# A change to a kernel

A Trainium2 kernel in raw Bass. Each change is traced through the code before it is run; then its result is given, and at the end why.

## The inputs

From the reference program:

~~~python
kernel_name = 'mk_flamingo_gated_d2_seqx_r8_eec3c5'
~~~

The reference program's inputs, by name, type and shape:

~~~text
x: float32 [64, 64, 256]
ctx_2048: float32 [64, 64, 256]
mask_BxSx4224_bf0: bool [64, 64, 528]
g_xattn: float32 [2]
g_ffn: float32 [2]
L0_xattn_wq: float32 [256, 256]
L0_xattn_wk: float32 [256, 256]
L0_xattn_wv: float32 [256, 256]
L0_xattn_wo: float32 [256, 256]
L0_ffn_w1: float32 [682, 256]
L0_ffn_w3: float32 [682, 256]
L0_ffn_w2: float32 [256, 682]
L1_xattn_w: float32 [256]
L1_xattn_u: float32 [256]
L1_ffn_router_w: float32 [256, 8]
L1_ffn_shared_gate: float32 [256, 256]
L1_ffn_shared_up: float32 [256, 256]
L1_ffn_shared_down: float32 [256, 256]
L1_ffn_w_gate: float32 [8, 256, 128]
L1_ffn_w_up: float32 [8, 256, 128]
L1_ffn_w_down: float32 [8, 128, 256]
~~~

## The kernel

This version passes the check below. Parts that the changes do not touch are left out, as marked.

~~~python
from contextlib import ExitStack
import concourse.bass as bass
from concourse import mybir
ALU = mybir.AluOpType
ACT = mybir.ActivationFunctionType
AX = mybir.AxisListType
F32 = mybir.dt.float32
F32R = mybir.dt.float32r
P = 128
EPS = 1e-5
NEG = -1e38
TRANSIT = [
# ... lines 13 to 19 stand in the diff
CHUNKS = [("M", c) for c in range(10)] + [("A", c) for c in range(6)]
SUMS = [("M", "y"), ("A", "y")]
# ... lines 22 to 25 left out
        self.on = {s: not fixed or 0 <= i - lag < blocks for s, lag in LAG.items()}
# ... lines 27 to 29 left out
        self.last = fixed and i == blocks + 1
    def count(self, stage, per, k):
        if self.fixed:
            return (self.i - LAG[stage]) * per + k
        return self.i * per + (k - LAG[stage] * per)
    def shared(self, order, name, bank=None):
# ... lines 36 to 51 left out
def build(nc, x, ctx_in, g_xattn, g_ffn, wqT, wkT, wvT, woT, w1T, w3T, w2T, decay, bonus, router,
          s_gate, s_up, s_down, e_gate, e_up, e_down, out, comb_dram):
    B, S, D = x.shape
    HID = w1T.shape[1]
    E, _, F = e_gate.shape
    NT = 4
    TOK = NT * P
    NB = B * S // TOK
    NS = TOK // S
    KH = D // P
    HC = -(-HID // P)
    HR = HID - (HC - 1) * P
    HALF = P // 2
# ... lines 65 to 74 left out
    with ExitStack() as stack:
        def sb(name, shape, dt=F32):
            return stack.enter_context(nc.sbuf_tensor(name, shape, dt))
        def sem(name):
            return stack.enter_context(nc.semaphore(name))
# ... lines 80 to 82 left out
        sums = [stack.enter_context(nc.psum_tensor(f"sums{n}", [P, TOK], F32)) for n in range(2)]
        qkv_h = sb("qkv_h", [P, 3, KH, D], F32R)
        qkv_l = sb("qkv_l", [P, 3, KH, D], F32R)
        wo = sb("wo", [P, KH, D])
        w13 = sb("w13", [P, 2, KH, HC * P], F32R)
        w2 = sb("w2", [P, HC, D], F32R)
        gate_h = sb("gate_h", [P, KH, MC, P], F32R)
        gate_l = sb("gate_l", [P, KH, MC, P], F32R)
        up_h = sb("up_h", [P, KH, MC, P], F32R)
# ... lines 92 to 99 stand in the diff
        minus_one = sb("minus_one", [P, NT])
        eps_row = sb("eps_row", [P, NT])
        before = sb("before", [P, E, E])
# ... lines 103 to 140 left out
        wk = sb("wk", [P, KH * 7 * wide])
# ... lines 142 to 149 left out
        def flat(h, c):
            return wk_parts[:, h, c, :]
        def seqs(h, c, first):
            return flat(h, c).rearrange("p (b s) -> p b s", b=NS)[:, :, first:first + S]
        OMAX, A2, E2, EV, DELTA, EA, EE = range(7)
        late = sb("late", [P, 3 * NT * D])
        x3, out_row = (late[:, n * NT * D:(n + 1) * NT * D].rearrange("p (t d) -> p t d", t=NT) for n in range(2))
        comb_sb = late[:, 2 * NT * D:].rearrange("p (a n) -> p a n", a=2)
# ... lines 158 to 173 stand in the diff
        consts_in, wo_in, route_in = sem("consts_in"), sem("wo_in"), sem("route_in")
        qkv_in = [sem(f"{name}_in") for name in ("wq", "wk", "wv")]
        tern_in, gate_in, up_in, down_in = sem("tern_in"), sem("gate_in"), sem("up_in"), sem("down_in")
        ident_zero, consts_set, gains_set, scan_zero, scan_set = (
            sem("ident_zero"), sem("consts_set"), sem("gains_set"), sem("scan_zero"), sem("scan_set"))
# ... lines 179 to 184 stand in the diff
        bn_done = {"A": sem("bn_done_a"), "W": sem("bn_done_w")}
        bn_seen = sem("bn_seen")
        mv_done = {"A": sem("mv_done_a"), "W": sem("mv_done_w")}
        var_done = {"A": sem("var_done_a"), "W": sem("var_done_w")}
        rstd_done = {"A": sem("rstd_done_a"), "W": sem("rstd_done_w")}
        shift_done = {"A": sem("shift_done_a"), "W": sem("shift_done_w")}
        z_done = {"A": sem("z_done_a"), "W": sem("z_done_w")}
        za_h_set, zm_h_set, smax_set, nsmax_set, rinv_set, rgain_set, vw_set = (
            sem("za_h_set"), sem("zm_h_set"), sem("smax_set"), sem("nsmax_set"), sem("rinv_set"), sem("rgain_set"), sem("vw_set"))
        omax_set, a2arg_set, e2arg_set, delta_set, clamp_set = (
            sem("omax_set"), sem("a2arg_set"), sem("e2arg_set"), sem("delta_set"), sem("clamp_set"))
        a2_set, e2_set, ea_set, ee_set, ev_set, scans_done, eev_set = (
            sem("a2_set"), sem("e2_set"), sem("ea_set"), sem("ee_set"), sem("ev_set"), sem("scans_done"), sem("eev_set"))
        ap_set, aq_set, num_set, den_set, dinv_set, yw_set = (
            sem("ap_set"), sem("aq_set"), sem("num_set"), sem("den_set"), sem("dinv_set"), sem("yw_set"))
        lmax_set, pexp_set, route_chain, combine_set, combT_out = (
            sem("lmax_set"), sem("pexp_set"), sem("route_chain"), sem("combine_set"), sem("combT_out"))
        rows_kept = sem("rows_kept")
        comb_in = [sem(f"comb_in{n}") for n in range(2)]
        up_full, tanh_done, gated_one, gated, weighted, hid_h_set, hid_l_set, down_done, sums_free = (
            sem("up_full"), sem("tanh_done"), sem("gated_one"), sem("gated"), sem("weighted"), sem("hid_h_set"),
            sem("hid_l_set"), sem("down_done"), sem("sums_free"))
        def bank_of(use):
            return TRANSIT.index(use) % 2
        def wait_full(eng, t, stage, name):
            n = bank_of((stage, name))
            eng.wait_ge(t_full[n], t.shared(TRANSIT, (stage, name), n))
            return transit[n]
        def wait_taken(eng, t, stage, *names, claims=None):
            last = {bank_of((stage, name)): name for name in names}
            for n, name in last.items():
                if claims is None or n != bank_of(claims):
                    eng.wait_ge(t_free[n], t.shared(TRANSIT, (stage, name), n))
        def free_of(stage, name):
            return t_free[bank_of((stage, name))]
        def is_tail(chunk):
            return chunk == ("A", HC - 1)
        def hidden_rows(chunk):
            return HALF if is_tail(chunk) else P
        def chunk_no(t, chunk):
            return t.shared(CHUNKS, chunk)
# ... lines 226 to 246 left out
        raw_qkv = wk[:, 0:n_qkv]
        raw13 = wk[:, n_qkv:n_qkv + n13].rearrange("p (w k e) -> p w k e", w=2, k=KH)
        raw2 = wk[:, n_qkv + n13:n_qkv + n13 + n2].rearrange("p (c e) -> p c e", c=HC)
        raw_gate, raw_up = (wk[:, n_qkv + n * MW:n_qkv + (n + 1) * MW] for n in range(2))
        raw_down = late[:, 0:MW]
        assert MW <= n13 and n_qkv + 2 * MW <= KH * 7 * wide
# ... lines 253 to 262 stand in the diff
        }
# ... lines 264 to 270 stand in the diff
        def _(sp):
            def attention_weights():
                for n, w in enumerate((wqT, wkT, wvT)):
                    sp.dma_start(parts[f"w{'qkv'[n]}"][0].rearrange("p (k e) -> p k e", k=KH),
                                 w.rearrange("(k p) e -> p k e", p=P)).then_inc(qkv_in[n], 16)
            def other_weights():
                sp.dma_start(raw13[:, 0], w1T.rearrange("(k p) e -> p k e", p=P)).then_inc(tern_in, 16)
                sp.dma_start(raw13[:, 1], w3T.rearrange("(k p) e -> p k e", p=P)).then_inc(tern_in, 16)
                full = (HC - 1) * P
                sp.dma_start(raw2[:, 0:HC - 1], w2T[0:full].rearrange("(c p) e -> p c e", p=P)).then_inc(tern_in, 16)
                sp.wait_ge(pads_set, 2)
                sp.dma_start(raw2[0:HR, HC - 1], w2T[full:HID]).then_inc(tern_in, 16)
                sp.dma_start(decay_sb[:], decay.rearrange("(h p) -> p h", p=P), allow_slow_non_contiguous=True).then_inc(consts_in, 16)
                sp.dma_start(bonus_sb[:], bonus.rearrange("(h p) -> p h", p=P), allow_slow_non_contiguous=True).then_inc(consts_in, 16)
# ... lines 285 to 294 stand in the diff
                    for k in range(KH):
                        sp.dma_start(four[:, k, 0:SC], shared[k * P:(k + 1) * P].rearrange("p (c f) -> p c f", f=P)).then_inc(s, 16)
                        sp.dma_start(four[:, k, SC:MC], expert[:, k * P:(k + 1) * P].rearrange("e p f -> p e f")).then_inc(s, 16)
            def turn(t):
                first = t.fixed and t.i == 0
                if first:
                    sp.dma_start(xa[:], x_rows[0]).then_inc(x_in, 16)
                    attention_weights()
                if t.second:
                    sp.wait_ge(low_set, SPLITS["down"])
                    sp.dma_start(attention_rows(t), x_rows[t.i]).then_inc(x_in, 16)
                if t.on["A"]:
                    if not first:
                        sp.wait_ge(rstd_done["A"], t.count("A", 2, 0))
                    sp.dma_start(ctx_row, ctx_rows[t.i]).then_inc(ctx_row_in, 16)
                    sp.dma_start(vals[S:P, :, 0], ctx_seqs[t.i, 0]).then_inc(ctx_val_in, 16)
                    sp.dma_start(vals[0:S, :, 1], ctx_seqs[t.i, 1]).then_inc(ctx_val_in, 16)
                    if not first and not t.second:
                        sp.wait_ge(sums_free, t.before(SUMS))
                        sp.dma_start(xa[:], x_rows[t.i]).then_inc(x_in, 16)
                if first:
                    other_weights()
                if t.on["M"]:
                    wait_taken(sp, t, "M", "combT")
# ... lines 319 to 325 stand in the diff
                        if not t.fixed or n > 2:
                            sp.wait_ge(weighted, n - 2)
                        sp.dma_start(comb_sb[:, c % 2], comb_dram[c - SC].partition_broadcast(P)).then_inc(comb_in[c % 2], 16)
                    sp.wait_ge(sums_free, t.shared(SUMS, ("M", "y")))
                    sp.dma_start(out_rows[t.i - LAG["M"]], out_row[:]).then_inc(out_done, 16)
            turns(sp, turn, turn, turn, turn)
            sp.wait_ge(out_done, 16 * NB)
            sp.wait_ge(combT_out, 16 * NB)
        @block.tensor
        def _(pe):
            pe.wait_ge(consts_set, 2)
            def keep_clock(count):
                for _ in range(count):
                    nc.tensor.matmul(up_ps[1][:, 0:P], ones[:], ones[:], start=True, stop=True)
            def weights_split(name):
                pe.wait_ge(low_set, SPLITS[name])
            def abs_sums():
                pe.wait_ge(abs_set, 4)
                pe.wait_ge(abs_w2_set, 1)
                nc.tensor.matmul(gate_ps[0][:, 0:3], ones[:], abs_sum[:], start=True, stop=True).then_inc(abs_all, 1)
            def claim(t, stage, name):
                n = bank_of((stage, name))
                before_me = t.shared(TRANSIT, (stage, name), n) - 1
                if not t.fixed or before_me > 0:
                    pe.wait_ge(t_free[n], before_me)
                return transit[n], t_full[n]
            def turn_rows(t, stage, name, source, h):
                bank, full = claim(t, stage, name)
# ... lines 354 to 356 left out
            def split_product(o, lhs, rhs, first, final, group=True):
                (lh, ll), (rh, rl) = lhs, rhs
                pairs = [(lh, rh)] + ([(lh, rl)] if rl is not None else []) + ([(ll, rh)] if ll is not None else [])
                for n, (a, b) in enumerate(pairs):
                    last = nc.tensor.matmul(o, a, b, start=first and n == 0, stop=final and n == len(pairs) - 1,
                                            skip_group_check=not group)
                return last
# ... lines 364 to 371 left out
            def q_and_k(t):
                wait_taken(pe, t, "A", "z0T0", "z0T1", claims=("A", "q0"))
                for w, name in enumerate("qk"):
                    if t.fixed and t.i == 0:
                        weights_split(f"w{name}")
                    for m in range(KH):
                        bank, full = claim(t, "A", f"{name}{m}")
# ... lines 379 to 383 left out
            def values(t):
                if t.fixed and t.i == 0:
                    weights_split("wv")
                for pair in range(2):
                    bank, full = claim(t, "A", f"v{pair}")
                    for r in range(2):
                        rows_ = slice((2 * pair + r) * P, (2 * pair + r + 1) * P)
# ... lines 391 to 394 left out
            def scores(t):
                wait_taken(pe, t, "A", "k0", "k1", claims=("A", "scores"))
                bank, full = claim(t, "A", "scores")
# ... lines 398 to 404 left out
            def probs_T(t):
                wait_taken(pe, t, "A", "scores", claims=("A", "pT"))
                bank, full = claim(t, "A", "pT")
# ... lines 408 to 410 left out
            def attend(t):
                wait_taken(pe, t, "A", "v0", "v1", "pT", claims=("A", "oT0"))
                pe.wait_ge(ctx_val_in, t.count("A", 32, 32))
                for h in range(KH):
                    bank, full = claim(t, "A", f"oT{h}")
# ... lines 416 to 420 left out
                    last.then_inc(full, 1)
            def project(t):
                wait_taken(pe, t, "A", "oT0", "oT1", claims=("A", "wo0"))
                if t.fixed and t.i == 0:
                    pe.wait_ge(wo_in, 16)
                for pair in range(2):
                    bank, full = claim(t, "A", f"wo{pair}")
# ... lines 428 to 431 left out
                    last.then_inc(full, 1)
            def y_T(t):
                pe.wait_ge(yw_set, t.count("W", KH, KH))
                for pair in range(2):
                    bank, full = claim(t, "W", f"yT{pair}")
                    for r in range(2):
                        for h in range(KH):
                            last = nc.tensor.transpose(bank[:, r * D + h * P:r * D + (h + 1) * P],
                                                       vw[:, h, (2 * pair + r) * P:(2 * pair + r + 1) * P], ident[:])
                    last.then_inc(full, 1)
# ... lines 442 to 458 stand in the diff
                wait_back(pe, gated, t, chunk, 2)
                if stage == "M":
                    _, z_h, z_l = experts_in(t)
                    for ps, wh, wl in ((gate_ps, gate_h, gate_l), (up_ps, up_h, up_l)):
                        for k in range(KH):
                            last = split_product(ps[pos][:], (wh[:, k, c], wl[:, k, c]), (z_h[:, k], z_l[:, k]),
                                                 k == 0, k == KH - 1)
                else:
# ... lines 467 to 470 left out
                    cols = slice(c * P, (c + 1) * P)
                    for w, ps in enumerate((gate_ps,) if is_tail(chunk) else (gate_ps, up_ps)):
                        for k in range(KH):
                            last = split_product(ps[pos][:], (w13[:, w, k, cols], None), (za_h[:, k], za_l[:, k]),
                                                 k == 0, k == KH - 1)
                last.then_inc(up_full, 1)
# ... lines 477 to 501 stand in the diff
                w, m = t.on["W"], t.on["M"]
                def m_up(*chunks):
                    for c in chunks if m else ():
                        up(t, ("M", c))
# ... lines 506 to 575 left out
                if first:
                    z_T(t1, "A", "z0T", za_row, 1)
# ... lines 578 to 584 stand in the diff
                    up(t, ("A", c))
                    if c >= 2:
                        down(t, ("A", c - 2))
# ... lines 588 to 606 left out
                for c in range(3, HC - 1):
                    f_up(c)
                z_T(t, "W", "z3T", zw_row, 2)
# ... lines 610 to 616 stand in the diff
                    for c in chunks:
                        up(t, ("M", c))
                def m_down(*chunks):
                    for c in chunks:
                        down(t, ("M", c))
# ... lines 622 to 631 left out
                m_down(MC - 3)
                z_T(t, "W", "z3T", zw_row, 2)
# ... lines 634 to 639 stand in the diff
                    if c == 1:
                        combine_T(t)
                    if c >= 3:
                        down(t, ("M", c - 3))
# ... lines 644 to 647 left out
        def _(act):
            def high(name):
                act.wait_ge(*loaded[name])
                raw, high_part, _ = parts[name]
                nc.scalar.activation(high_part, raw, ACT.Copy).then_inc(high_set, 1)
# ... lines 653 to 658 left out
            def high_parts(t, stage, which, dst, done):
                for h in range(KH):
                    bank = wait_full(act, t, stage, f"{which}{h}")
                    nc.scalar.activation(dst[:, h], bank[:], ACT.Copy).then_inc(done, 1)
# ... lines 663 to 698 left out
            def softmax(t):
# ... lines 700 to 704 left out
                last.then_inc(free_of("A", "scores"), 1)
            def probs_T(t):
                bank = wait_full(act, t, "A", "pT")
                nc.scalar.activation(probsT, bank[:], ACT.Copy).then_inc(free_of("A", "pT"), 1)
            def attend(t):
                for h in range(KH):
                    bank = wait_full(act, t, "A", f"oT{h}")
                    nc.scalar.activation(qo[:, h], bank[:], ACT.Copy).then_inc(free_of("A", f"oT{h}"), 1)
            def k_wide(t):
                for h in range(KH):
                    bank = wait_full(act, t, "W", f"z2T{h}")
                    nc.scalar.activation(kw[:, h, :, 1:S1], bank[:].rearrange("p (b s) -> p b s", b=NS), ACT.Copy).then_inc(free_of("W", f"z2T{h}"), 1)
# ... lines 717 to 720 left out
                nc.scalar.activation(seqs(h, E2, 1), seqs(h, E2, 1), ACT.Exp).then_inc(e2_set, 1)
            def readouts(t, h):
# ... lines 723 to 730 stand in the diff
                pos = CHUNKS.index(chunk) % 2
                act.wait_ge(up_full, chunk_no(t, chunk))
                wait_back(act, hid_l_set, t, chunk, 2)
                n = hidden_rows(chunk)
                nc.scalar.activation(act_sb[0:n, pos], gate_ps[pos][0:n], ACT.Tanh,
# ... lines 736 to 742 stand in the diff
                if stage == "M" and c >= SC:
                    act.wait_ge(weighted, scaled_chunk(t, c))
                else:
                    act.wait_ge(gated, chunk_no(t, chunk))
                wait_back(act, down_done, t, chunk, 2)
                n = hidden_rows(chunk)
                nc.scalar.activation(hid_h[0:n, pos], act_sb[0:n, pos], ACT.Copy).then_inc(hid_h_set, 1)
            def turn(t):
# ... lines 751 to 789 left out
                if first:
                    act.wait_ge(tern_in, 64)
                    act.wait_ge(low_set, SPLITS["wv"])
                    nc.scalar.activation(spare2, raw2, ACT.Abs, accum_out=abs_sum[:, 2:3]).then_inc(abs_w2_set, 1)
# ... lines 794 to 797 left out
                m_chunk(5, high=False)
                probs_T(t)
                if w:
# ... lines 801 to 807 stand in the diff
                normalise(t, "A", 2, xa, za_row, rstd_a, shift_a)
                m_chunk(8)
                high_parts(t, "A", "z1T", za_h, za_h_set)
                if first:
                    high("gate")
# ... lines 813 to 827 left out
                    normalise(t1, "A", 1, attention_rows(t1), za_row, rstd_a, shift_a)
                if w:
# ... lines 830 to 835 stand in the diff
                if first:
                    high_parts(t1, "A", "z0T", za_h, za_h_set)
                if w:
                    route(t)
                keep_context(t)
            def second(t):
# ... lines 842 to 858 left out
                for c in range(1, HC):
                    if c == HC - 1:
                        high_parts(t, "W", "z3T", zm_h, zm_h_set)
                    squash(t, ("A", c))
# ... lines 863 to 868 stand in the diff
                keep_context(t)
            def closing(t):
# ... lines 871 to 888 left out
                squash(t, ("M", MC - 1))
                normalise(t, "W", 2, recurrence_out(t)[0], zw_row, rstd_w, shift_w)
# ... lines 891 to 896 stand in the diff
                    squash(t, ("M", c))
                    if c == 1:
# ... lines 899 to 903 left out
        @block.gpsimd
        def _(pool):
# ... lines 906 to 911 stand in the diff
            nc.gpsimd.memset(eps_row[:], EPS)
            nc.gpsimd.memset(ident[:], 0.0).then_inc(ident_zero, 1)
            nc.gpsimd.memset(before[:], 1.0).then_inc(ident_zero, 1)
            pool.wait_ge(ident_zero, 2)
            nc.gpsimd.affine_select(out=before[:], in_=before[:], compare_op=ALU.is_gt, fill=0.0, base=0,
                                    pattern=[[1, E], [-1, E]], channel_multiplier=0).then_inc(consts_set, 1)
            nc.gpsimd.affine_select(out=ident[:], in_=ident[:], compare_op=ALU.not_equal, fill=1.0, base=0,
                                    pattern=[[-1, P]], channel_multiplier=1).then_inc(consts_set, 1)
            def row_factors(t, stage, n, stats, nmean, var, rstd, shift):
                pool.wait_ge(mv_done[stage], t.count(stage, 2, n))
                nc.gpsimd.tensor_tensor(var[:], stats[:, :, 1], eps_row[:], ALU.add).then_inc(var_done[stage], 1)
# ... lines 923 to 926 left out
                nc.gpsimd.tensor_tensor(shift[:], nmean[:], rstd[:], ALU.mult).then_inc(shift_done[stage], 1)
            def inputs(t, h):
                pool.wait_ge(omax_set, t.count("W", KH, h + 1))
                nc.gpsimd.tensor_tensor(seqs(h, E2, 1), kw[:, h, :, 1:S1], seqs(h, OMAX, 1), ALU.subtract).then_inc(e2arg_set, 1)
            def weigh_inputs(t, h):
                pool.wait_ge(e2_set, t.count("W", KH, h + 1))
                pool.wait_ge(vw_set, t.count("W", 1, 1))
                nc.gpsimd.tensor_tensor(seqs(h, EV, 1), seqs(h, E2, 1), vw[:, h].rearrange("p (b s) -> p b s", b=NS),
                                        ALU.mult).then_inc(ev_set, 1)
            def weigh_now(t, h):
                pool.wait_ge(ee_set, t.count("W", KH, h + 1))
                pool.wait_ge(scans_done, t.count("W", 2 * KH, 2 * h + 2))
                nc.gpsimd.tensor_tensor(seqs(h, A2, 1), flat(h, EE)[:, 0:TOK].rearrange("p (b s) -> p b s", b=NS),
# ... lines 940 to 948 stand in the diff
                if c >= SC:
                    pool.wait_ge(gated, chunk_no(t, chunk))
                    pool.wait_ge(comb_in[c % 2], t.count("M", 8 * E, 16 * ((c - SC) // 2 + 1)))
                    nc.gpsimd.tensor_tensor(act_sb[:, pos], act_sb[:, pos], comb_sb[:, pos], ALU.mult).then_inc(weighted, 1)
            def turn(t):
# ... lines 954 to 987 left out
                m_low(7)
                m_weigh(8)
                m_low(8)
                m_weigh(9)
                m_low(9)
                for c in range(HC):
                    if w and c == 2:
                        row_factors(t, "W", 2, mv_w, nmean_w, var_w, rstd_w, shift_w)
                    if t.fixed and t.i == 0 and c == 3:
                        row_factors(Turn(1, NB, True), "A", 1, mv_a, nmean_a, var_a, rstd_a, shift_a)
                    low_hidden(t, ("A", c))
            def second(t):
                row_factors(t, "W", 1, mv_w, nmean_w, var_w, rstd_w, shift_w)
                for step in (inputs, weigh_inputs, weigh_now):
                    for h in range(KH):
                        step(t, h)
                row_factors(t, "A", 2, mv_a, nmean_a, var_a, rstd_a, shift_a)
                for c in range(3):
                    low_hidden(t, ("A", c))
                row_factors(t, "W", 2, mv_w, nmean_w, var_w, rstd_w, shift_w)
                for c in range(3, HC):
                    low_hidden(t, ("A", c))
            def closing(t):
                def m_low(c):
                    low_hidden(t, ("M", c))
                def m_weigh(c):
# ... lines 1014 to 1047 left out
        def _(dve):
            def low(name):
                raw, high_part, low_part = parts[name]
                dve.wait_ge(high_set, SPLITS[name])
                nc.vector.tensor_tensor(low_part, raw, high_part.bitcast(F32), ALU.subtract).then_inc(low_set, 1)
# ... lines 1053 to 1066 left out
            def ternary_scales():
# ... lines 1068 to 1075 left out
                nc.vector.tensor_scalar(s_prod[:, 0:1], scales[:, 0:1], scales[:, 1:2], scales[:, 2:3], ALU.mult, ALU.mult).then_inc(tern_chain, 1)
# ... lines 1077 to 1085 left out
            def absolute_sums():
                dve.wait_ge(tern_in, 64)
                for w, (_, raw, spare) in enumerate(TERNARY[:2]):
                    if w:
                        dve.wait_ge(abs_set, 2 * w)
                    nc.vector.scalar_tensor_tensor(spare, raw, -1.0, raw, ALU.mult, ALU.max).then_inc(abs_set, 1)
                    dve.wait_ge(abs_set, 2 * w + 1)
                    nc.vector.tensor_reduce(abs_sum[:, w:w + 1], spare, AX.XY, ALU.add).then_inc(abs_set, 1)
            def ternary_weights():
                dve.wait_ge(abs_set, 4)
                dve.wait_ge(abs_w2_set, 1)
# ... lines 1097 to 1102 stand in the diff
                        last = nc.vector.scalar_tensor_tensor(place, raw[:, :, part], half_s[:, w:w + 1], below[:, :, part],
                                                              ALU.is_gt, ALU.subtract)
                    last.then_inc(tern_set, 1)
            def statistics(t, stage, n, rows_in, bn, mv):
# ... lines 1107 to 1112 left out
                dve.sem_inc(bn_seen, 1)
# ... lines 1114 to 1116 left out
            def low_parts(t, stage, which, high_part, low_part, done_high, n, per):
                for h in range(KH):
                    bank = wait_full(dve, t, stage, f"{which}{h}")
                    dve.wait_ge(done_high, t.count(stage, per, n + h + 1))
                    nc.vector.tensor_tensor(low_part[:, h], bank[:], high_part[:, h].bitcast(F32),
                                            ALU.subtract).then_inc(free_of(stage, f"{which}{h}"), 1)
            def row_max(t):
                bank = wait_full(dve, t, "A", "scores")
# ... lines 1125 to 1132 left out
            def add_attention(t):
                xa = attention_rows(t)
                dve.wait_ge(rgain_set, t.count("A", 1, 1))
                for pair in range(2):
# ... lines 1137 to 1141 left out
                    last.then_inc(free_of("A", f"wo{pair}"), 1)
            def add_sums(t, stage, gain, rows_in, rows_out):
                dve.wait_ge(down_done, chunk_no(t, (stage, (MC if stage == "M" else HC) - 1)))
# ... lines 1145 to 1153 left out
            def gate(t, chunk):
                pos = CHUNKS.index(chunk) % 2
                n = chunk_no(t, chunk)
                dve.wait_ge(tanh_done, n)
                mine = act_sb[0:hidden_rows(chunk), pos]
                ups = gate_ps[pos][HALF:P] if is_tail(chunk) else up_ps[pos][:]
# ... lines 1160 to 1165 stand in the diff
                    dve.wait_ge(combT_out, t.count("M", 16, 16))
                nc.vector.tensor_tensor_scan(flat(h, OMAX), decay_row[:, h].rearrange("p b s -> p (b s)"),
                                             kw[:, h].rearrange("p b s -> p (b s)"), NEG, ALU.add, ALU.max).then_inc(omax_set, 1)
            def exponents(t, h):
                dve.wait_ge(omax_set, t.count("W", KH, h + 1))
                nc.vector.scalar_tensor_tensor(seqs(h, A2, 1), seqs(h, OMAX, 0), decay_sb[:, h:h + 1], seqs(h, OMAX, 1),
                                               ALU.add, ALU.subtract).then_inc(a2arg_set, 1)
                nc.vector.scalar_tensor_tensor(flat(h, DELTA)[:, 0:TOK].rearrange("p (b s) -> p b s", b=NS), kw[:, h, :, 1:S1],
                                               bonus_sb[:, h:h + 1], seqs(h, OMAX, 0), ALU.add, ALU.subtract).then_inc(delta_set, 1)
            def clamps(t, h):
                dve.wait_ge(delta_set, t.count("W", KH, h + 1))
                nc.vector.tensor_scalar(flat(h, EA)[:, 0:TOK], flat(h, DELTA)[:, 0:TOK], 0.0, None, ALU.max).then_inc(clamp_set, 1)
                nc.vector.tensor_scalar(flat(h, EE)[:, 0:TOK], flat(h, DELTA)[:, 0:TOK], 0.0, None, ALU.min).then_inc(clamp_set, 1)
            def scans(t, h):
                dve.wait_ge(a2_set, t.count("W", KH, h + 1))
                dve.wait_ge(ev_set, t.count("W", KH, h + 1))
                nc.vector.tensor_tensor_scan(flat(h, EV), flat(h, A2), flat(h, EV), 0.0, ALU.mult, ALU.add).then_inc(scans_done, 1)
                nc.vector.tensor_tensor_scan(flat(h, E2), flat(h, A2), flat(h, E2), 0.0, ALU.mult, ALU.add).then_inc(scans_done, 1)
            def in_seqs(part):
                return part[:, 0:TOK].rearrange("p (b s) -> p b s", b=NS)
            def read_states(t, h):
                dve.wait_ge(ea_set, t.count("W", KH, h + 1))
                dve.wait_ge(scans_done, t.count("W", 2 * KH, 2 * h + 2))
                nc.vector.tensor_tensor(in_seqs(flat(h, DELTA)), in_seqs(flat(h, EA)), seqs(h, EV, 0), ALU.mult).then_inc(ap_set, 1)
                nc.vector.tensor_tensor(in_seqs(flat(h, EA)), in_seqs(flat(h, EA)), seqs(h, E2, 0), ALU.mult).then_inc(aq_set, 1)
            def add_now(t, h):
                dve.wait_ge(eev_set, t.count("W", KH, h + 1))
                dve.wait_ge(ap_set, t.count("W", KH, h + 1))
                nc.vector.tensor_tensor(in_seqs(flat(h, DELTA)), in_seqs(flat(h, DELTA)), seqs(h, A2, 1), ALU.add).then_inc(num_set, 1)
                dve.wait_ge(aq_set, t.count("W", KH, h + 1))
                nc.vector.tensor_tensor(flat(h, EE)[:, 0:TOK], flat(h, EA)[:, 0:TOK], flat(h, EE)[:, 0:TOK], ALU.add).then_inc(den_set, 1)
# ... lines 1197 to 1200 left out
            def quotient(t, h):
                dve.wait_ge(dinv_set, t.count("W", 2 * KH, 2 * h + 2))
                dve.wait_ge(num_set, t.count("W", KH, h + 1))
                nc.vector.tensor_tensor(vw[:, h], flat(h, DELTA)[:, 0:TOK], flat(h, EE)[:, 0:TOK], ALU.mult).then_inc(yw_set, 1)
            def add_recurrence(t):
                rows_out = recurrence_out(t)[0]
                for pair in range(2):
                    bank = wait_full(dve, t, "W", f"yT{pair}")
                    two = slice(2 * pair, 2 * pair + 2)
                    last = nc.vector.scalar_tensor_tensor(rows_out[:, two].rearrange("p r d -> p (r d)"), bank[:], gains[:, 1:2],
# ... lines 1211 to 1227 stand in the diff
                nc.vector.tensor_reduce(psum_e[:], pexp[:], AX.X, ALU.add)
                nc.vector.tensor_tensor(beats[:], other, mine, ALU.is_gt)
                chained(nc.vector.tensor_tensor(ties[:], other, mine, ALU.is_equal))
                chained(nc.vector.tensor_tensor(ties[:], ties[:], before[:].unsqueeze(1).broadcast_to([P, NT, E, E]), ALU.mult))
                chained(nc.vector.tensor_tensor(beats[:], beats[:], ties[:], ALU.add))
                nc.vector.reciprocal(pinv[:], psum_e[:])
                chained(nc.vector.tensor_reduce(ranks[:], beats[:], AX.X, ALU.add))
                chained(nc.vector.tensor_scalar(ranks[:], ranks[:], 1.5, None, ALU.is_lt))
# ... lines 1236 to 1242 stand in the diff
                def m_gate(c):
                    if m:
                        gate(t, ("M", c))
# ... lines 1246 to 1286 left out
                    quotient(t, 0)
                add_attention(t)
# ... lines 1289 to 1295 stand in the diff
                    read_states(t, 1)
                    add_now(t, 1)
# ... lines 1298 to 1319 left out
                for c in range(3 if first else 2, HC - 1):
                    gate(t, ("A", c))
# ... lines 1322 to 1327 stand in the diff
                    route(t)
                add_sums(t, "A", gain_f[:, 0:1], xa, x2)
            def second(t):
# ... lines 1331 to 1362 left out
                gate(t, ("A", 2))
                add_recurrence(t)
                wait_taken(dve, t, "W", "yT0", "yT1")
                statistics(t, "W", 2, x2, bn_w, mv_w)
                for c in range(3, HC - 1):
# ... lines 1368 to 1373 stand in the diff
                def m_gate(c):
                    gate(t, ("M", c))
                rows, z_h, z_l = recurrence_out(t)
# ... lines 1377 to 1438 left out
~~~

## The check

Each version is built for the chip and then run in the instruction-level simulator with its race detector on. The run must end, and the outputs must be finite and agree with the reference within bounds. A version can fail by a data race, a semaphore race, a deadlock, NaN or inf, wrong values, a read of memory that it has not written, or a refusal by the build. The simulator fills memory that was never written with NaN and refuses most reads of bytes that still belong to an earlier tile.

## Change 1, to the kernel above

~~~diff
--- before.py
+++ after.py
@@ -13,7 +13,7 @@
     ("A", "ctxT0"), ("A", "ctxT1"), ("M", "combT"), ("W", "z2T0"), ("W", "z2T1"), ("A", "z0T0"), ("A", "z0T1"),
     ("A", "q0"), ("A", "q1"), ("A", "k0"), ("A", "k1"), ("A", "v0"), ("A", "v1"), ("A", "scores"), ("A", "pT"),
     ("A", "oT0"), ("A", "oT1"), ("A", "wo0"), ("A", "wo1"), ("A", "z1T0"), ("A", "z1T1"), ("W", "yT0"), ("W", "yT1"),
-    ("W", "z3T0"), ("W", "z3T1"), ("W", "route"),
+    ("W", "z3T0"), ("W", "z3T1"), ("W", "route"), ("W", "logits"),
 ]
 SECOND = [("A", "z0T0"), ("A", "z0T1"), ("A", "q0"), ("A", "q1"), ("A", "k0"), ("A", "k1"), ("A", "v0"), ("A", "v1"),
           ("A", "ctxT0"), ("A", "ctxT1"), ("W", "z2T0"), ("W", "z2T1")] + TRANSIT[TRANSIT.index(("A", "scores")):]
@@ -92,8 +92,8 @@
         up_l = sb("up_l", [P, KH, MC, P], F32R)
         down_h = sb("down_h", [P, MC, D], F32R)
         down_l = sb("down_l", [P, MC, D], F32R)
-        route_w = sb("route_w", [P, KH, E])
-        route_hl = sb("route_hl", [P, KH, 2, E], F32R)
+        RW = P // NT
+        route_w = sb("route_w", [P, KH, RW])
         ident = sb("ident", [P, P])
         ones = sb("ones", [P, P])
         minus_half = sb("minus_half", [P, NT])
@@ -158,16 +158,15 @@
         assert 2 * TOK == NT * D and MC * D <= 3 * NT * D
         zm_h = sb("zm_h", [P, KH, TOK], F32R)
         zm_l = sb("zm_l", [P, KH, TOK], F32R)
-        logits = sb("logits", [P, NT, E])
         lmax = sb("lmax", [P, NT])
         pexp = sb("pexp", [P, NT, E])
         psum_e = sb("psum_e", [P, NT])
         pinv = sb("pinv", [P, NT])
-        rank = sb("rank", [P, NT])
         beats, ties = (flat(1, c)[:, 0:NT * E * E].rearrange("p (r e f) -> p r e f", r=NT, e=E) for c in (DELTA, EA))
         ranks = sb("ranks", [P, NT, E])
-        combine = sb("combine", [P, NT, E])
-        combT_sb = flat(0, OMAX)[0:E, 0:TOK]
+        combine = sb("combine", [P, E, NT])
+        combT_sb = flat(0, OMAX)[0:NT * E, 0:P]
+        logitsT = flat(1, OMAX)[:, 0:P]
         act_sb = sb("act_sb", [P, 2, TOK])
         hid_h = sb("hid_h", [P, 2, TOK], F32R)
         hid_l = sb("hid_l", [P, 2, TOK], F32R)
@@ -179,6 +178,7 @@
         abs_set, abs_w2_set, abs_all, tern_chain, tern_set = (
             sem("abs_set"), sem("abs_w2_set"), sem("abs_all"), sem("tern_chain"), sem("tern_set"))
         pads_set, high_set, low_set = sem("pads_set"), sem("high_set"), sem("low_set")
+        tail_in, tail_l_set = sem("tail_in"), sem("tail_l_set")
         x_in, ctx_row_in, ctx_val_in, out_done = sem("x_in"), sem("ctx_row_in"), sem("ctx_val_in"), sem("out_done")
         t_full = [sem(f"t_full{n}") for n in range(2)]
         t_free = [sem(f"t_free{n}") for n in range(2)]
@@ -253,10 +253,9 @@
         spare13 = wk[:, n_qkv + n13 + n2:n_qkv + n13 + n2 + KH * HID].rearrange("p (k e) -> p k e", k=KH)
         spare2 = wk[:, 0:n2].rearrange("p (c e) -> p c e", c=HC)
         assert n_qkv + n13 + n2 + KH * HID <= KH * 7 * wide and n2 <= n_qkv
-        SPLITS = {name: n + 1 for n, name in enumerate(("wq", "wk", "wv", "route", "down", "gate", "up"))}
+        SPLITS = {name: n + 1 for n, name in enumerate(("wq", "wk", "wv", "down", "gate", "up"))}
         flat4 = "p k c f -> p (k c f)"
         parts = {
-            "route": (route_w[:], route_hl[:, :, 0], route_hl[:, :, 1]),
             "gate": (raw_gate, gate_h[:].rearrange(flat4), gate_l[:].rearrange(flat4)),
             "up": (raw_up, up_h[:].rearrange(flat4), up_l[:].rearrange(flat4)),
             "down": (raw_down, down_h[:].rearrange("p c e -> p (c e)"), down_l[:].rearrange("p c e -> p (c e)")),
@@ -264,7 +263,7 @@
         for n, name in enumerate(("wq", "wk", "wv")):
             parts[name] = (raw_qkv[:, n * KH * D:(n + 1) * KH * D], qkv_h[:, n].rearrange("p k e -> p (k e)"),
                            qkv_l[:, n].rearrange("p k e -> p (k e)"))
-        loaded = {"wq": (qkv_in[0], 16), "wk": (qkv_in[1], 16), "wv": (qkv_in[2], 16), "route": (route_in, 16),
+        loaded = {"wq": (qkv_in[0], 16), "wk": (qkv_in[1], 16), "wv": (qkv_in[2], 16),
                   "gate": (gate_in, 32 * KH), "up": (up_in, 32 * KH), "down": (down_in, 32)}
         block = stack.enter_context(nc.Block())
         @block.sync
@@ -285,10 +284,12 @@
                 sp.dma_start(gains[:, 0:2], g_xattn.partition_broadcast(P)).then_inc(consts_in, 16)
                 sp.dma_start(gains[:, 2:4], g_ffn.partition_broadcast(P)).then_inc(consts_in, 16)
                 sp.dma_start(wo[:], woT.rearrange("(k p) e -> p k e", p=P)).then_inc(wo_in, 16)
-                sp.dma_start(route_w[:], router.rearrange("(k p) e -> p k e", p=P)).then_inc(route_in, 16)
+                sp.dma_start(route_w[:, :, 0:E], router.rearrange("(k p) e -> p k e", p=P)).then_inc(route_in, 16)
                 down = raw_down.rearrange("p (c e) -> p c e", c=MC)
                 sp.dma_start(down[:, 0:SC], s_down.rearrange("(c p) e -> p c e", p=P)).then_inc(down_in, 16)
                 sp.dma_start(down[:, SC:MC], e_down.rearrange("e f d -> f e d")).then_inc(down_in, 16)
+                sp.wait_ge(abs_w2_set, 1)
+                sp.dma_start(raw2[HALF:HALF + HR, HC - 1], w2T[full:HID]).then_inc(tail_in, 16)
                 for n, (raw, shared, expert, s) in enumerate(((raw_gate, s_gate, e_gate, gate_in), (raw_up, s_up, e_up, up_in))):
                     sp.wait_ge(tern_set, n + 2)
                     four = raw.rearrange("p (k c f) -> p k c f", k=KH, c=MC)
@@ -319,7 +320,7 @@
                     if not t.fixed or t.count("M", 1, 0) > 0:
                         for half in comb_in:
                             sp.wait_ge(half, t.count("M", 8 * E, 0))
-                    sp.dma_start(comb_dram, combT_sb).then_inc(combT_out, 16)
+                    sp.dma_start(comb_dram.rearrange("e (r n) -> (e r) n", r=NT), combT_sb).then_inc(combT_out, 16)
                     sp.wait_ge(combT_out, t.count("M", 16, 16))
                     for c in range(SC, MC):
                         n = scaled_chunk(t, c)
@@ -442,17 +443,19 @@
             def route(t):
                 wait_taken(pe, t, "W", "z3T0", "z3T1", claims=("W", "route"))
                 if t.fixed and t.i == LAG["W"]:
-                    weights_split("route")
+                    pe.wait_ge(route_in, 16)
                 bank, full = claim(t, "W", "route")
                 _, z_h, z_l = recurrence_out(t)
-                for r in range(NT):
-                    rows_ = slice(r * P, (r + 1) * P)
-                    for k in range(KH):
-                        nc.tensor.matmul(bank[:, 2 * r * E:2 * (r + 1) * E], z_h[:, k, rows_], route_hl[:, k].rearrange("p a e -> p (a e)"),
-                                         start=k == 0, stop=False)
-                        last = nc.tensor.matmul(bank[:, 2 * r * E:(2 * r + 1) * E], z_l[:, k, rows_], route_hl[:, k, 0],
-                                                start=False, stop=k == KH - 1)
+                for k in range(KH):
+                    for a, z in enumerate((z_h, z_l)):
+                        for r in range(NT):
+                            last = nc.tensor.matmul(bank[r * RW:(r + 1) * RW, 0:P], route_w[:, k], z[:, k, r * P:(r + 1) * P].bitcast(F32),
+                                                    start=k == 0 and a == 0, stop=k == KH - 1 and a == 1, tile_position=(0, r * RW))
                 last.then_inc(full, 1)
+            def logits_T(t):
+                wait_taken(pe, t, "W", "route", claims=("W", "logits"))
+                bank, full = claim(t, "W", "logits")
+                nc.tensor.transpose(bank[:, 0:P], logitsT, ident[:]).then_inc(full, 1)
             def up(t, chunk):
                 stage, c = chunk
                 pos = CHUNKS.index(chunk) % 2
@@ -477,25 +480,25 @@
             def combine_T(t):
                 pe.wait_ge(combine_set, t.count("M", 1, 1))
                 bank, full = claim(t, "M", "combT")
-                for r in range(NT):
-                    last = nc.tensor.transpose(bank[0:E, r * P:(r + 1) * P], combine[:, r], ident[:])
-                last.then_inc(full, 1)
+                nc.tensor.transpose(bank[0:NT * E, 0:P], combine[:].rearrange("p e r -> p (e r)"), ident[:]).then_inc(full, 1)
             def down(t, chunk):
                 stage, c = chunk
                 pos = CHUNKS.index(chunk) % 2
                 final = c == (MC if stage == "M" else HC) - 1
                 pe.wait_ge(hid_h_set, chunk_no(t, chunk))
-                pe.wait_ge(hid_l_set, chunk_no(t, chunk))
+                if is_tail(chunk):
+                    pe.wait_ge(tail_l_set, t.count("A", 1, 1))
+                else:
+                    pe.wait_ge(hid_l_set, chunk_no(t, chunk))
                 if c == 0:
                     n = t.shared(SUMS, (stage, "y")) - 1
                     if not t.fixed or n > 0:
                         pe.wait_ge(sums_free, n)
-                n = hidden_rows(chunk)
-                w = (down_h[:, c], down_l[:, c]) if stage == "M" else (w2[0:n, c], None)
+                w = (down_h[:, c], down_l[:, c]) if stage == "M" else (w2[:, c], None)
                 for r in range(NT):
                     rows_ = slice(r * P, (r + 1) * P)
-                    last = split_product(sums[r // 2][:, (r % 2) * D:(r % 2 + 1) * D],
-                                         (hid_h[0:n, pos, rows_], hid_l[0:n, pos, rows_]), w, c == 0 and r % 2 == 0, final, group=False)
+                    hid = hid_h[:, pos, rows_], None if is_tail(chunk) else hid_l[:, pos, rows_]
+                    last = split_product(sums[r // 2][:, (r % 2) * D:(r % 2 + 1) * D], hid, w, c == 0 and r % 2 == 0, final, group=False)
                 last.then_inc(down_done, 1)
             def turn(t):
                 first, t1 = t.fixed and t.i == 0, Turn(1, NB, True)
@@ -578,7 +581,10 @@
                 if w:
                     route(t)
                 down(t, ("A", HC - 2))
-                keep_clock(3)
+                if w:
+                    logits_T(t)
+                else:
+                    keep_clock(3)
                 down(t, ("A", HC - 1))
             def second(t):
                 def f_up(c):
@@ -610,7 +616,7 @@
                 f_up(HC - 1)
                 route(t)
                 down(t, ("A", HC - 2))
-                keep_clock(3)
+                logits_T(t)
                 down(t, ("A", HC - 1))
             def closing(t):
                 def m_up(*chunks):
@@ -634,6 +640,7 @@
                 m_down(MC - 2)
                 route(t)
                 m_down(MC - 1)
+                logits_T(t)
             def last(t):
                 for c in range(MC):
                     up(t, ("M", c))
@@ -723,8 +730,11 @@
                 act.wait_ge(clamp_set, t.count("W", 2 * KH, 2 * h + 2))
                 nc.scalar.activation(flat(h, EA)[:, 0:TOK], flat(h, EA)[:, 0:TOK], ACT.Exp, scale=-1.0).then_inc(ea_set, 1)
                 nc.scalar.activation(flat(h, EE)[:, 0:TOK], flat(h, EE)[:, 0:TOK], ACT.Exp).then_inc(ee_set, 1)
+            def keep_logits(t):
+                bank = wait_full(act, t, "W", "route")
+                nc.scalar.activation(logitsT, bank[:, 0:P], ACT.Copy).then_inc(free_of("W", "route"), 1)
             def route(t):
-                wait_taken(act, t, "W", "route")
+                wait_taken(act, t, "W", "logits")
                 nc.scalar.activation(pexp[:], pexp[:], ACT.Exp).then_inc(pexp_set, 1)
             def squash(t, chunk):
                 stage, c = chunk
@@ -736,7 +746,7 @@
                                      scale=0.5 if stage == "M" else half_s[0:n, 0:1]).then_inc(tanh_done, 1)
             def combine_T(t):
                 bank = wait_full(act, t, "M", "combT")
-                nc.scalar.activation(combT_sb, bank[0:E], ACT.Copy).then_inc(free_of("M", "combT"), 1)
+                nc.scalar.activation(combT_sb, bank[0:NT * E, 0:P], ACT.Copy).then_inc(free_of("M", "combT"), 1)
             def high_hidden(t, chunk):
                 stage, c = chunk
                 pos = CHUNKS.index(chunk) % 2
@@ -801,7 +811,6 @@
                     readouts(t, 1)
                 attend(t)
                 if first:
-                    high("route")
                     high("down")
                 m_chunk(6)
                 m_chunk(7)
@@ -830,6 +839,8 @@
                     high_parts(t, "W", "z3T", zm_h, zm_h_set)
                 high_hidden(t, ("A", HC - 2))
                 squash(t, ("A", HC - 1))
+                if w:
+                    keep_logits(t)
                 high_hidden(t, ("A", HC - 1))
                 if w:
                     keep_rows(t)
@@ -863,6 +874,7 @@
                     high_hidden(t, ("A", c - 1))
                     if c == 4:
                         normalise(t, "W", 2, x2, zw_row, rstd_w, shift_w)
+                keep_logits(t)
                 high_hidden(t, ("A", HC - 1))
                 keep_rows(t)
                 route(t)
@@ -891,6 +903,7 @@
                 high_hidden(t, ("M", MC - 2))
                 high_parts(t, "W", "z3T", recurrence_out(t)[1], zm_h_set)
                 high_hidden(t, ("M", MC - 1))
+                keep_logits(t)
                 route(t)
             def last(t):
                 for c in range(MC):
@@ -906,6 +919,7 @@
             nc.gpsimd.memset(raw2[:, HC - 1], 0.0).then_inc(pads_set, 1)
             tail = w13[:, 0, :, (HC - 1) * P:].rearrange("p k (a e) -> p k a e", a=2)
             nc.gpsimd.memset(tail[:, :, :, HR:].bitcast(F32), 0.0).then_inc(pads_set, 1)
+            nc.gpsimd.memset(route_w[:, :, E:], 0.0)
             nc.gpsimd.memset(ones[:], 1.0)
             nc.gpsimd.memset(minus_half[:], -0.5)
             nc.gpsimd.memset(minus_one[:], -1.0)
@@ -940,9 +954,12 @@
                                         vw[:, h].rearrange("p (b s) -> p b s", b=NS), ALU.mult).then_inc(eev_set, 1)
             def low_hidden(t, chunk):
                 pos = CHUNKS.index(chunk) % 2
+                if is_tail(chunk):
+                    pool.wait_ge(tail_l_set, t.count("A", 1, 1))
+                    pool.sem_inc(hid_l_set, 1)
+                    return
                 pool.wait_ge(hid_h_set, chunk_no(t, chunk))
-                n = hidden_rows(chunk)
-                nc.gpsimd.tensor_tensor(hid_l[0:n, pos], act_sb[0:n, pos], hid_h[0:n, pos].bitcast(F32), ALU.subtract).then_inc(hid_l_set, 1)
+                nc.gpsimd.tensor_tensor(hid_l[:, pos], act_sb[:, pos], hid_h[:, pos].bitcast(F32), ALU.subtract).then_inc(hid_l_set, 1)
             def weigh_chunk(t, chunk):
                 c = chunk[1]
                 pos = CHUNKS.index(chunk) % 2
@@ -1097,6 +1114,8 @@
                 for w, (places, raw, below) in enumerate(TERNARY):
                     if w:
                         dve.wait_ge(tern_set, w)
+                    if raw is raw2:
+                        dve.wait_ge(tail_in, 16)
                     nc.vector.tensor_scalar(below, raw, neg_half_s[:, w:w + 1], None, ALU.is_lt).then_inc(tern_chain, 1)
                     dve.wait_ge(tern_chain, 3 + w)
                     for place, part in places:
@@ -1160,6 +1179,10 @@
                 nc.vector.scalar_tensor_tensor(mine, mine, 1.0, gate_ps[pos][0:hidden_rows(chunk)], ALU.add, ALU.mult).then_inc(gated_one, 1)
                 dve.wait_ge(gated_one, n)
                 nc.vector.tensor_tensor(mine, mine, ups, ALU.mult).then_inc(gated, 1)
+            def low_tail(t):
+                pos = CHUNKS.index(("A", HC - 1)) % 2
+                dve.wait_ge(hid_h_set, chunk_no(t, ("A", HC - 1)))
+                nc.vector.tensor_tensor(hid_h[HALF:P, pos], act_sb[0:HALF, pos], hid_h[0:HALF, pos].bitcast(F32), ALU.subtract).then_inc(tail_l_set, 1)
             def running_max(t, h):
                 wait_taken(dve, t, "W", f"z2T{h}")
                 if h == 0 and t.on["M"]:
@@ -1211,17 +1234,15 @@
                                                           x2[:, two].rearrange("p r d -> p (r d)"), ALU.mult, ALU.add)
                     last.then_inc(free_of("W", f"yT{pair}"), 1)
             def route(t):
-                bank = wait_full(dve, t, "W", "route")
-                both = bank[:, 0:2 * NT * E].rearrange("p (r a e) -> p r a e", r=NT, a=2)
+                bank = wait_full(dve, t, "W", "logits")
+                scores = bank[:, 0:P].rearrange("p (r a) -> p r a", r=NT)[:, :, 0:E]
                 step = [0]
                 def chained(ins):
                     step[0] += 1
                     ins.then_inc(route_chain, 1)
-                    dve.wait_ge(route_chain, t.count("W", 9, step[0]))
-                chained(nc.vector.tensor_copy(logits[:], both[:, :, 1]))
-                chained(nc.vector.tensor_tensor(logits[:], logits[:], both[:, :, 0], ALU.add))
-                chained(nc.vector.tensor_reduce(lmax[:], logits[:], AX.X, ALU.max))
-                nc.vector.tensor_tensor(pexp[:], logits[:], lmax[:].unsqueeze(2).broadcast_to([P, NT, E]), ALU.subtract).then_inc(free_of("W", "route"), 1)
+                    dve.wait_ge(route_chain, t.count("W", 7, step[0]))
+                chained(nc.vector.tensor_reduce(lmax[:], scores, AX.X, ALU.max))
+                nc.vector.tensor_tensor(pexp[:], scores, lmax[:].unsqueeze(2).broadcast_to([P, NT, E]), ALU.subtract).then_inc(free_of("W", "logits"), 1)
                 dve.wait_ge(pexp_set, t.count("W", 1, 1))
                 mine = pexp[:].unsqueeze(3).broadcast_to([P, NT, E, E])
                 other = pexp[:].unsqueeze(2).broadcast_to([P, NT, E, E])
@@ -1236,7 +1257,7 @@
                 chained(nc.vector.tensor_tensor(ranks[:], ranks[:], pexp[:], ALU.mult))
                 if t.on["M"]:
                     wait_taken(dve, t, "M", "combT")
-                nc.vector.tensor_tensor(combine[:], ranks[:], pinv[:].unsqueeze(2).broadcast_to([P, NT, E]), ALU.mult).then_inc(combine_set, 1)
+                nc.vector.tensor_tensor(combine[:].rearrange("p e r -> p r e"), ranks[:], pinv[:].unsqueeze(2).broadcast_to([P, NT, E]), ALU.mult).then_inc(combine_set, 1)
             def turn(t):
                 first, t1 = t.fixed and t.i == 0, Turn(1, NB, True)
                 w, m = t.on["W"], t.on["M"]
@@ -1289,7 +1310,6 @@
                 wait_taken(dve, t, "A", "wo0", "wo1")
                 statistics(t, "A", 2, xa, bn_a, mv_a)
                 if first:
-                    low("route")
                     low("down")
                 m_gate(7)
                 if w:
@@ -1322,6 +1342,7 @@
                 if w:
                     low_parts(t, "W", "z3T", zm_h, zm_l, zm_h_set, 0, KH)
                 gate(t, ("A", HC - 1))
+                low_tail(t)
                 if first:
                     low_parts(t1, "A", "z0T", za_h, za_l, za_h_set, 0, 2 * KH)
                 if w:
@@ -1368,6 +1389,7 @@
                     gate(t, ("A", c))
                 low_parts(t, "W", "z3T", zm_h, zm_l, zm_h_set, 0, KH)
                 gate(t, ("A", HC - 1))
+                low_tail(t)
                 route(t)
                 add_sums(t, "A", gain_f[:, 0:1], rows, x2)
             def closing(t):
~~~

### Trace

1. Hunks in order, no judgement.
 - TRANSIT gains ("W","logits") at its end; SECOND inherits it through its slice.
 - `route_w` becomes [P,KH,RW] F32 with RW = 32; `route_hl` goes.
 - `logits` and `rank` go; `combine` becomes [P,E,NT]; `combT_sb` becomes [NT*E,P]; `logitsT` overlays `flat(1, OMAX)`.
 - Semaphores `tail_in` and `tail_l_set` are new. SPLITS, `parts` and `loaded` lose "route".
 - SP: `route_w` is loaded into columns 0:E; a second copy of the w2 tail goes to partitions HALF:HALF+HR of `raw2[:, HC-1]`; the `comb_dram` view changes.
 - PE: `route` is column-tiled; `logits_T` is new; `combine_T` is one transpose; tail `down` uses 128 rows and no low operand.
 - ACT: `keep_logits` is new; `route` waits on "logits"; `high("route")` goes.
 - Pool: a memset of `route_w[:, :, E:]`; `low_hidden` on the tail is only a wait and `sem_inc`.
 - DVE: a `tail_in` wait, `low_tail`, a shorter route chain, a `combine` store in e,r order; `low("route")` goes.

2. Shapes. `2 * TOK == NT * D` with NT=4 and TOK=512 gives D=256 and KH=2. HC is 6. MC = 10 chunks with E experts among them; `NT*E` must fit 128 partitions and E ≤ RW, which E=8 meets (32 rows). SBUF: `route_w` grows, but `route_hl`, `logits` and `rank` disappear, so space does not grow noticeably.

3. Transit order. Indices are z3T0 23, z3T1 24, route 25, logits 26, so route uses bank 1 and logits bank 0. The list length becomes odd; does bank alternation break? `bank_of` takes the index in TRANSIT modulo 2, so ctxT0 stays on bank 0, and a claim on bank 0 then waits for the logits release. Releases: route once by ACT `keep_logits`, logits once by the DVE `pexp` subtraction. One per use, as `claim` requires. The body of `shared` is left out; its calls pass the list and bank, so the new entry is counted.

4. Route matmuls. For k=0,a=0 the four r each have `start`; for k=1,a=1 each has `stop`. Outputs are partitions 32r..32r+31, columns 0:128, `tile_position=(0, 32r)`. Do four open groups in one bank clear each other? The Trainium skill's PSUM page states that on trn2 `first_mm` clears the bank only in the quadrants written and that groups in different quadrants are independent. All four share row tile 0 and have different column tiles, which may access one bank together. The operands are `route_w` F32 and z `.bitcast(F32)`: matching types, 128 contraction rows, 32 stationary columns. Closed.

5. Who writes `route_w`? Columns 0:E come from the DMA, waited for by `pe.wait_ge(route_in, 16)` at t.i == LAG["W"]. Columns E:32 come from the Pool memset, issued ahead of both `affine_select`s carrying `consts_set`; PE begins with `consts_set` ≥ 2. Each Q7 core works its queue in order, and a later instruction's completion needs all cores, so the memset is covered. The DMA and memset bytes are disjoint. Rows E..31 of each quadrant become zeros, so `logitsT` is fully defined.

6. Logits path. `keep_logits` copies bank 1 [128,128] to `logitsT`, then frees it. `wait_taken(pe, t, "W", "route", claims=("W", "logits"))`: route is on bank 1, claims is bank 0, so the wait is kept and covers the copy. The transpose gives [token, r*32+e]; `scores` is r=4, a=32, cut to 0:E. Each DVE op has one PSUM tensor input. The chained calls are lmax 1, is_equal 2, mult 3, add 4, ranks reduce 5, is_lt 6, mult 7: matches `t.count("W", 7, ...)`.

7. Does `logitsT` clobber a live OMAX? In the turn, the OMAX reads (`exponents`, `inputs`) feed num and den, then `yw_set`, y_T, z3T and route, so they precede the copy. The next `running_max(t, 1)` is on DVE, which has already waited for t_full of logits, so the transpose has read it. `beats` and `ties` use DELTA and EA; `combT_sb` uses h=0. Closed.

8. Combine. `combine` as "p (e r)" transposed gives row e*4+r; `comb_dram` "(e r) n" has row e*4+r at tokens r*128.., the same order. The DVE store through "p e r -> p r e" has shape [P,NT,E] as its inputs do. Closed.

9. SPLITS. The order is wq1 wk2 wv3 down4 gate5 up6. `high("route")` and `low("route")` both leave ahead of "down", so `high_set` and `low_set` stay aligned.

10. Tail weights. SP waits `abs_w2_set` ≥ 1; ACT's Abs needs `tern_in` 64, whose four DMAs were issued before, and low_set at wv. No cycle. The memset of all of `raw2[:, HC-1]` was seen by SP through `pads_set`. The absolute sum reads raw2 before the copy arrives, so the scale is not doubled. DVE waits `tail_in` if `raw is raw2`; the TERNARY list is left out, and that identity rests on it holding this object. `tern_set` 3, needed by the up load, follows on a DMA issued earlier. Unfilled rows stay 0 and ternarise to 0.

11. Tail down. `low_tail` writes `hid_h[64:128, 1]` (A5 has index 15, pos 1) after `hid_h_set` of A5. PE's old reads, down(A3), finished before: `high_hidden` waited two chunks back on `down_done`. Both SBUF inputs start at partition 0. PE waits `tail_l_set`, so high and low rows are both present, and w2 rows 64.. repeat rows 0..: h·w + l·w. The tuple `hid_h[...], None if ... else ...` parses as a pair. Rows HR..63 come from zeroed w13 columns and are finite.

12. Deadlock. ACT: squash(A5), `keep_logits`, `high_hidden(A5)`. PE: up(A5), route, down(A4), logits_T, down(A5). DVE: low_parts z3T, gate(A5), `low_tail`, route. Route needs the z3T releases, before gate(A5) on DVE; keep_logits needs route; low_tail needs high_hidden(A5), which needs gated A5 and down(A3). logits_T needs down(A4), fed by Pool. No cycle. In closing, PE runs route, m_down(9), logits_T; ACT runs high_hidden(9), keep_logits, route. Closed.

13. `pool.sem_inc(hid_l_set, 1)`: could down(A4)'s wait be met by this increment before A4's subtraction increments? Pool first waits `tail_l_set`, which follows `hid_h_set` of A5; nothing printed makes that follow A4's `hid_l` completion (only A3's). The Trainium skill's PSUM page warns that a sequencer increment may fire before earlier engine work completes. So there is a thin formal window: A4's subtraction would have to outlast squash, gate, high copy and low_tail of A5. Both increments are from one engine in program order, and whether this form of increment overtakes is not shown. Open but narrow. Consumers of the tail count (squash two chunks on) get act_sb freed by low_tail through the same wait.

14. Weighing. Layouts, counts and waits close. The riskiest new access is DVE's write of `hid_h[HALF:P]`, closed by `pe.wait_ge(tail_l_set, t.count("A", 1, 1))` and the `hid_h_set` wait. The residual doubt is step 13's increment, a possible semaphore race, then the unseen TERNARY identity. The forecast is a pass.

Verdict before the run: it passes the check (chance of passing: 73 in 100).

### Result

The version failed with a semaphore race.

~~~text
SemaphoreRace: Pool (I-3778) increments semaphore 185:hid_l_set from 5 to 6 and is not ordered after PE (I-584)'s wait for it >= 5, which can be met by Pool (I-3776) (incremented it to 5) and also by this update: on hardware the wait may pass after either.
~~~

## Trying a fix

Step 13 found this: I-3778 is the tail's `pool.sem_inc(hid_l_set, 1)`, from 5 to 6; I-3776 is A4's subtraction, and I-584 is likely `down(A4)`'s wait. The repair can order the tail's increment after A4's completed one, inside `low_hidden`, which serves every turn.

~~~diff
--- before.py
+++ after.py
@@ -957,4 +957,5 @@
                 if is_tail(chunk):
                     pool.wait_ge(tail_l_set, t.count("A", 1, 1))
+                    pool.wait_ge(hid_l_set, chunk_no(t, chunk) - 1)
                     pool.sem_inc(hid_l_set, 1)
                     return
~~~

The tail's increment now follows the completed increment to 5 that PE's wait counts, so it can no longer stand in for it. The awaited count comes from Pool's own earlier subtraction, so no cycle arises, and the totals per turn stay the same. The remaining risk is a second fault further on, where the first turn had not yet run the new route matmuls, `logits_T` and the reordered combine. Those layouts and counts trace cleanly, so a pass is likely. Chance of passing: 82 in 100.

The patched version passed the check.

The pass confirms that the added wait, `pool.wait_ge(hid_l_set, chunk_no(t, chunk) - 1)`, cures the race and closes no cycle; the patched version was not run on a chip. That `chunk_no(t, chunk) - 1` is A4's count in every turn rests on `shared`, whose body is left out; the message shows the counts 5 and 6 once. The route, combine and tail hunks passed together, none tested alone. Nothing of the change is undone; Pool only gives up passing A4's own unfinished work at the tail.

## Why change 1 failed

One rule decides the case: for a wait for at least a count, an increment that the wait did not count is safe when it is ordered after the wait, or after the increments that the wait counted. The tail's increment was ordered after neither: Pool waited only for `tail_l_set`, which follows A3's low part but neither A4's subtraction nor PE's wait for 5. Before the change, the tail's increment rode on a Pool subtraction behind A4's on the same queue, not on a separate sequencer step.

On a chip, the PSUM page says a sequencer increment can fire while earlier engine work is in flight, so in the failing version PE could read A4's `hid_l` early. That window is narrow; no run showed wrong output, so the harm is unclear.

The trace in hindsight. Step 13 reached the place, then set it aside as "Open but narrow". It weighed how long A4's subtraction would have to last, although an unordered increment needs no likely timing to be a semaphore race. The same step had already found only A3's low part in the chain and had cited the warning about sequencer increments. Step 14 then forecast a pass over that open suspicion.

Step 5 held: the `route_w` memset is covered by the later Pool instructions that carry `consts_set`, and the patched version passed with it untouched. Step 12 held too: with the order of steps on PE, ACT and DVE unchanged, the patched version ran to its end.

To carry over. For an increment on a counter that others wait on, such as a standalone `sem_inc` in place of an engine instruction's own, check for each wait that does not count it that something orders it after that wait, or after the completed increments that the wait counts. For a standalone `sem_inc`, queue position behind an engine instruction that has not been waited for, and an unlikely delay, do not settle it.
